# A change to a kernel

A Trainium2 kernel in Tile. Each change is traced through the code before it is run; then its result is given, and at the end why.

## The inputs

The reference program's inputs, by name, type and shape:

~~~text
L0_attn_x: float32 [16, 512, 128]
L0_attn_wave_w: float32 [16, 128]
L0_attn_wave_b: float32 [16]
L0_attn_kernel_w: float32 [512, 128]
L0_attn_kernel_b: float32 [512]
L0_attn_out_w: float32 [128, 128]
L0_ffn_w12: float32 [8, 512, 128]
L0_ffn_w3: float32 [8, 128, 256]
L0_ffn_gate_w: float32 [8, 128]
L0_c: float32 [16, 128]
L0_wmod: float32 [128, 768]
~~~

## The kernel

This version passes the check below. Parts that the changes do not touch are left out, as marked.

~~~python
from contextlib import ExitStack
import concourse.bass as bass
import concourse.tile as tile
from concourse import mybir
from concourse.masks import make_identity
from concourse._compat import with_exitstack
from concourse.ap import dram_disjoint_views
FP = mybir.dt.float32
BF = mybir.dt.bfloat16
F16 = mybir.dt.float16
I16 = mybir.dt.int16
I32 = mybir.dt.int32
U8 = mybir.dt.uint8
AF = mybir.ActivationFunctionType
ALU = mybir.AluOpType
AX = mybir.AxisListType
PSUM = bass.MemoryType.PSUM
B, L, C = 16, 512, 128
H, K = 8, 64
E, FF = 8, 256
P = 128
NT = L // P
BW = 8
NA = L // BW
NE = K + 1
NCOL = L + 2 * NE
FAR = 1.0e5
TIE = 2.0 ** -19
GRID = 32.0
LN_EPS = 1e-5
MIN_FREQ, MAX_FREQ = 1.0, 16.0
D = C // H
NQ = H // 2
GB = 4
NG = B // GB
NP = GB // 2
GR = GB * BW
PADB = 5
NSLOT = NA + 1
CL = 33
REG = B * L
MT = 512
NTL = B * L // MT + E - 2
SKIP = 2 * E * REG
SUB = 2.0 ** 18
# ... lines 46 to 63 left out
):
    nc = tc.nc
    V, S, G, T = nc.vector, nc.scalar, nc.gpsimd, nc.tensor
    def pool(name, bufs, **kw):
        return ctx.enter_context(tc.tile_pool(name=name, bufs=bufs, **kw))
# ... lines 69 to 72 left out
    ps_m = pool("ps_m", 3, space=PSUM)
    big = pool("big", 1)
    attn_scope = ExitStack()
    work = attn_scope.enter_context(tc.tile_pool(name="work", bufs=2))
    setup_scope = ExitStack()
    setup = setup_scope.enter_context(tc.tile_pool(name="setup", bufs=1))
    def vtile(name):
        return ps_v.tile([P, 2, L], FP, tag="v", name=name)
    def mtile(name):
        return ps_m.tile([P, L], FP, tag="m", name=name)
    def load(name, src, shape, eng=None):
        t = const.tile(shape, FP, name=name)
        (eng or nc.sync).dma_start(t, src)
        return t
    xrows = x.rearrange("b (a r) d -> (b a) (r d)", r=BW)
    def load_x(p):
        t = work.tile([P, BW, C], FP, tag="xin", name="xin")
        nc.sync.dma_start(t, xrows[p * P : (p + 1) * P].rearrange("p (r d) -> p r d", r=BW))
        return t
    c_sb = load("c_sb", cT, [P, B])
    xins = [load_x(0), load_x(1)]
    wm_sb = setup.tile([P, 6 * C], FP, tag="wm", name="wm_sb")
    nc.scalar.dma_start(wm_sb, wmod)
    kwr = setup.tile([P, H, K], FP, tag="kwr", name="kwr")
    nc.scalar.dma_start(kwr, kernel_wT.rearrange("c (h k) -> c h k", h=H))
    ident = const.tile([P, P], FP, name="ident")
    make_identity(nc, ident)
    sc = const.tile([P, B], FP, name="sc")
# ... lines 101 to 106 left out
    modr = setup.tile([B, 6, C], FP, tag="modr", name="modr")
    S.copy(modr.rearrange("b m c -> b (m c)"), gp[:, 0 : 6 * C])
    mod_d = dram.tile([B, 6, C], FP, name="mod_d")
    gsg = setup.tile([B, C], FP, tag="gsg", name="gsg")
# ... lines 111 to 120 left out
    def rstd(rs, var, src):
        t = src.tile(list(rs.shape), FP, tag="t", name="t")
        ve = src.tile(list(rs.shape), FP, tag="ve", name="ve")
# ... lines 124 to 134 left out
    class Work:
        def __init__(self, fn, lag=0, **cost):
            self.fn, self.lag, self.cost = fn, lag, cost
            if "pe" in cost:
                cost["bank"] = 1
    late, paced = [], []
    def later(fn):
        if paced:
            late.append(fn)
        else:
            fn()
    def flush():
        for fn in late:
            fn()
        late.clear()
    class Group:
        def __init__(self, g):
            self.g, self.rws, self.zcs, self.turned = g, {}, {}, 0
        def begin(self):
            self.hT = big.tile([P, GB, NA, BW], FP, tag="hT", name="hT", bufs=2)
            self.mv = work.tile([P, NP, BW, 2], FP, tag="mv", name="mv", bufs=1)
            self.u = [xins.pop(0) for _ in range(NP)]
            self.bc = []
            for p in range(NP):
                bc = work.tile([P, 2, C], FP, tag="bc1", name="bc")
# ... lines 160 to 166 left out
        def moments(self, p, h):
            st = work.tile([P, 2, 6], FP, tag="st", name="st")
            for k in range(2):
                r = 2 * h + k
                V.bn_stats(st[:, k, :], self.u[p][:, r, :])
                V.bn_aggr(self.mv[:, p, r, :], st[:, k, :])
        def root(self):
            self.rs = work.tile([P, NP, BW], FP, tag="rs1", name="rs", bufs=1)
            self.nb = work.tile([P, NP, BW], FP, tag="nb1", name="nb1", bufs=1)
            return rstd(self.rs, self.mv[:, :, :, 1], work)
        def shift(self):
            V.scalar_tensor_tensor(self.nb, self.mv[:, :, :, 0], -1.0, self.rs, ALU.mult, ALU.mult)
        def scale(self, p, h):
            for r in (2 * h, 2 * h + 1):
                S.activation(
                    self.u[p][:, r, :], self.u[p][:, r, :], AF.Identity,
                    bias=self.nb[:, p, r : r + 1], scale=self.rs[:, p, r : r + 1],
                )
        def modulate(self, p, h, k, eng=G):
            u = self.u[p][:, h * BW // 2 : (h + 1) * BW // 2]
            eng.tensor_tensor(
                u, u, self.bc[p][:, 1 - k : 2 - k, :].to_broadcast([P, BW // 2, C]),
                (ALU.mult, ALU.add)[k],
            )
        def store(self, p):
            u = self.u[p]
            z_d = zds[self.g, p] = dram.tile([2, NQ, L + BW, 2 * D], FP, name=f"z_d{self.g}_{p}")
            for n in range(2):
                ps = slice(n * NA, (n + 1) * NA)
                uq = u[ps].rearrange("a r (q d) -> a r q d", q=NQ)
                for q in range(NQ):
                    nc.sync.dma_start(
                        z_d[n, q, 0:L, :].rearrange("(a r) d -> a r d", r=BW), uq[:, :, q, :]
# ... lines 200 to 203 left out
        def turn(self, p, h):
            hr = BW // 2
            tp = mtile("htp").rearrange("p (r b a) -> p r b a", r=hr, b=2)
            for k in range(hr):
                T.transpose(
                    tp[:, k].rearrange("p b a -> p (b a)"), self.u[p][:, h * hr + k, :], ident
                )
            later(lambda: self.turned_by(tp, p, h))
        def turned_by(self, tp, p, h):
            hr = BW // 2
            for n in range(2):
                S.copy(
                    self.hT[:, 2 * p + n, :, h * hr : (h + 1) * hr],
                    tp[:, :, n, :].rearrange("p r a -> p a r"),
                )
            self.turned += 1
        def pieces(self, eng=G):
            two = [(p, h) for h in range(2) for p in range(NP)]
            out = [Work(self.begin)]
            for p in range(NP):
                out += [Work(lambda p=p, h=h: self.moments(p, h), dve=0.9) for h in range(4)]
            root = []
            out += [Work(lambda: root.extend(self.root()))]
            out += [Work(lambda: [root.pop(0)() for _ in range(4)], dve=0.9) for _ in range(3)]
            out += [Work(self.shift, dve=0.2)]
            out += [
                Work(lambda p=p, h=h: self.scale(p, h), act=0.6, lag=int(h == p == 0))
                for p in range(NP) for h in range(4)
            ]
            for k in range(2):
                out += [
                    Work(lambda p=p, h=h, k=k: self.modulate(p, h, k, eng), pool=1.3, lag=int(k == 0))
                    for p, h in two
                ]
            out += [Work(lambda p=p, h=h: self.turn(p, h), pe=0.7, act=1.3, lag=1) for p, h in two]
            out += [Work(lambda p=p: self.store(p)) for p in range(NP)]
            return out
        def waves(self):
            wt = mtile("wt")
            for b in range(GB):
                T.matmul(
                    wt[32 * b : 32 * b + 32], wv_sb[:, b % 2, :],
                    self.hT[:, b].rearrange("p c r -> p (c r)"), start=True, stop=True,
                    skip_group_check=True,
                )
            self.wr = work.tile([P, L], FP, tag="ev", name="wr", bufs=3)
            later(lambda: S.activation(self.wr, wt, AF.Identity, bias=wvb_sb))
        def gates(self):
            tp = mtile("wtp").rearrange("p (i t) -> p i t", i=NT)
            for i in range(NT):
                T.transpose(tp[:, i, :], self.wr[:, i * P : (i + 1) * P], ident)
            full = self.full = [P, GB * NT, H]
            self.f = work.tile(full, FP, tag="f", name="f", bufs=1)
            self.rf = work.tile(full, FP, tag="rf", name="rf", bufs=1)
            self.vl = work.tile(full, FP, tag="vl", name="vl", bufs=1)
            tv = tp.rearrange("p i (b k) -> p b i k", b=GB)
            later(lambda: S.activation(self.tokens(self.f), tv[:, :, :, 0:H], AF.Sigmoid))
            later(lambda: S.activation(self.tokens(self.vl), tv[:, :, :, H : 2 * H], AF.Tanh))
        def parts(self, o, step):
            return [prm[:, :, :, o + step * k : o + step * k + 2] for k in range(3)]
        def pairs(self, t):
            return t.rearrange("p t (q n) -> p t q n", n=2)
        def spacing(self):
            V.tensor_scalar(self.f, self.f, MAX_FREQ - MIN_FREQ, MIN_FREQ, ALU.mult, ALU.add)
            V.reciprocal(self.rf, self.f)
        def split(self, val, o, step):
            box = {}
            def first():
                parts, v = self.parts(o, step), self.pairs(val())
                rest = box["rest"] = work.tile([P, GB * NT, NQ, 2], FP, tag="split", name="rest", bufs=1)
                V.tensor_copy(parts[0], v)
                V.tensor_tensor(rest, v, parts[0], ALU.subtract)
            def second():
                parts, rest = self.parts(o, step), box["rest"]
                V.tensor_copy(parts[1], rest)
                V.tensor_tensor(rest, rest, parts[1], ALU.subtract)
                V.tensor_copy(parts[2], rest)
            return [Work(first, dve=0.5), Work(second, dve=0.8)]
        def tokens(self, t):
            return t.rearrange("p (b i) h -> p b i h", i=NT)
        def center(self, k):
            rfp, vcp = self.parts(R_RF, 4), self.parts(R_C, 4)
            if k == 0:
                rel = crel.unsqueeze(1).unsqueeze(3).to_broadcast([P, GB, NT, H])
                rest = self.rest = work.tile(self.full, FP, tag="split", name="rest", bufs=1)
# ... lines 289 to 293 left out
            if k == 1:
                rel = crel.unsqueeze(1).unsqueeze(3).to_broadcast([P, GB, NT, H])
                vc = self.vc = work.tile(self.full, FP, tag="vc", name="vc", bufs=1)
# ... lines 297 to 299 left out
            elif k == 2:
# ... lines 301 to 303 left out
                V.tensor_copy(vcp[1], self.pairs(rest))
            else:
                V.tensor_tensor(self.pairs(rest), self.pairs(rest), vcp[1], ALU.subtract)
                V.tensor_copy(vcp[2], self.pairs(rest))
        def rows(self, b):
            tp = mtile("rtp").bitcast(BF)[:, 0:L].rearrange("p (i t) -> p i t", i=NT)
            for i in range(NT):
                T.transpose(tp[:, i, :], prm[:, b * NT + i].rearrange("p q r -> p (q r)"), idb)
            rw = self.rws[b] = work.tile([P, L], BF, tag="rw", name="rw", bufs=2 * GB)
            later(lambda: S.copy(rw, tp.rearrange("p i t -> p (i t)")))
        def ends(self, b, k):
            if k == 0:
                za = self.za = work.tile([P, 2, 2, 32], FP, tag="za", name="za")
                for s, (c, r) in enumerate(((0, 0), (NA - 1, BW - 1))):
                    V.tensor_scalar(za[:, s], hm[:, s], self.hT[:, b, c, r : r + 1], None, ALU.mult)
                zc = self.zcs[b] = work.tile([P, 2, P], FP, tag="zc", name="zc", bufs=2 * GB)
# ... lines 320 to 326 left out
        def taps(self):
            out = [Work(self.waves, pe=1.3, act=0.7, lag=1), Work(self.gates, pe=0.7, act=0.6, lag=1)]
            out += [Work(self.spacing, dve=1.2, lag=1)]
            out += [
                Work(lambda: V.tensor_scalar(self.vl, self.vl, -1.0, 16.0, ALU.mult, ALU.add), dve=0.25)
            ]
            out += self.split(lambda: self.rf, R_RF, 4) + self.split(lambda: self.vl, R_L, 2)
            out += self.split(lambda: self.f, R_F, 2)
            out += [Work(lambda k=k: self.center(k), dve=0.85) for k in range(4)]
            for b in range(GB):
                out += [
                    Work(lambda b=b: self.ends(b, 0), dve=0.5, pool=0.3),
                    Work(lambda b=b: self.rows(b), pe=0.6, act=0.6, lag=int(b == 0)),
                    Work(lambda b=b: self.ends(b, 1), pe=0.3, act=0.5, lag=1),
                ]
            return out
    KW = (NA + 2) * GR
    KROWS = 2 * (K + 2 * PADB)
    kds = [dram.tile([KROWS, NA + 2, GR], FP, name=f"kd{k}") for k in range(2)]
    kts = [big.tile([P, NSLOT, 2, GR], FP, name=f"kt{k}") for k in range(2)]
    def kernel_values(gr, q, k):
        kd_ = kds[q % 2]
        kp = mtile("kp")
        T.matmul(
            kp, kw[:, q].rearrange("p k n -> p (k n)"),
            gr.hT[:, :, 16 * k : 16 * k + 16].rearrange("p b c r -> p c b r"), start=True, stop=True,
        )
        later(lambda: kernel_rows(kp, q, k))
    def kernel_rows(kp, q, k):
        kd_ = kds[q % 2]
        ev = work.tile([P, L], FP, tag="ev", name="ev", bufs=3)
        S.activation(ev, kp, AF.Identity, bias=kbc[:, q : q + 1])
        cols = slice(1 + 16 * k, 17 + 16 * k)
        nc.sync.dma_start(kd_[2 * PADB : KROWS - 2 * PADB, cols].rearrange("p c t -> p (c t)"), ev)
        for o, p0 in ((0, 0), (KROWS - 2 * PADB, P - 2)):
            nc.sync.dma_start(
                kd_[o : o + 2 * PADB, cols].rearrange("(k n) c t -> n k (c t)", n=2),
                ev[p0 : p0 + 2].unsqueeze(1).to_broadcast([2, PADB, L]),
            )
    def load_kernel(q, k):
        kd_, kt = kds[q % 2], kts[q % 2]
        m = min(4, NSLOT - 4 * k)
        s1, s0 = NA - 4 * k, NA - 4 * k - m + 1
        a0, a1 = max(0, s0 - NA // 2 - 2), min(NA - 1, s1 + NA // 2 + 1)
        row = 2 * (PADB + K // 2 + a0 - s1)
        src = bass.AP(
            kd_.tensor, kd_.offset + row * KW + s1 * GR,
            [[KW, 2 * (a1 - a0 + 1)], [2 * KW - GR, m], [1, 2 * GR]],
        )
        nc.sync.dma_start(
            kt[2 * a0 : 2 * a1 + 2, 4 * k : 4 * k + m].rearrange("p s n t -> p s (n t)"), src
        )
    NLOAD = (NSLOT + 3) // 4
    kw = const.tile([P, NQ, K, 2], FP, name="kw")
# ... lines 381 to 383 left out
    kbc = const.tile([P, NQ], FP, name="kbc")
    for n in range(2):
        nc.scalar.dma_start(
            kbc[n:P:2, :], kernel_b.rearrange("(q n k) -> n k q", q=NQ, n=2)[n]
        )
    zero = const.tile([P, 193], FP, name="zero")
# ... lines 390 to 400 left out
    for k in range(4):
        kernel_values(first, 0, k)
    for f in begin[-NP:]:
        f.fn()
    for k in range(NLOAD):
        load_kernel(0, k)
    idb = const.tile([P, P], BF, name="idb")
    V.tensor_copy(idb, ident)
    negn = const.tile([P, P], BF, name="negn")
    V.tensor_scalar(negn, ident, -SUB, None, ALU.mult)
    ones = const.tile([P, P], FP, name="ones")
    G.memset(ones, 1.0)
    wv_sb = const.tile([P, 2, 32], FP, name="wv_sb")
    wvb_sb = const.tile([P, 1], FP, name="wvb_sb")
# ... lines 415 to 425 left out
    toki = const.tile([P, NT], I32, name="toki")
    G.iota(toki, pattern=[[P, NT]], base=0, channel_multiplier=1)
    tok = const.tile([P, NT], FP, name="tok")
    V.tensor_copy(tok, toki)
    crel = const.tile([P, NT], FP, name="crel")
# ... lines 431 to 433 left out
    ow = const.tile([P, 2, C], FP, name="ow")
    for q in range(NQ):
        src = out_wT[q * 2 * D : (q + 1) * 2 * D, :]
        for k in range(2):
            o = 64 * (q % 2) + 32 * k
            nc.scalar.dma_start(ow[o : o + 32, q // 2, :], src)
    kd = const.tile([P, NQ, 2, 2, K // 2], FP, name="kd")
    dv = kd.rearrange("p q s n k -> p s q n k")
    sv = kwr.rearrange("p (q n) k -> p q n k", n=2)
    M = K // 2
# ... lines 444 to 447 left out
    bd = const.tile([P, NQ], FP, name="bd")
    bnx = const.tile([P, NQ], FP, name="bnx")
    G.memset(bnx, 0.0)
    bv = kernel_b.rearrange("(q n k) -> n k q", q=NQ, n=2)
    for s in range(2):
        for n in range(2):
# ... lines 454 to 457 left out
    R_RF, R_C, R_L, R_ONE, R_F, NR = 0, 2, 12, 18, 21, 32
    NV = BW + 1
    I_E, I_0, I_F = NV, NV + 1, NV + 2
    par = const.tile([P, 1], FP, name="par")
# ... lines 462 to 464 left out
    npar = const.tile([P, 1], FP, name="npar")
    V.tensor_scalar(npar, par, -1.0, 1.0, ALU.mult, ALU.add)
    hsel = const.tile([P, 2, 2 * D], FP, name="hsel")
    odd = setup.tile([P, 2], FP, tag="t1", name="odd")
# ... lines 469 to 477 left out
    pi = setup.tile([P, 1], mybir.dt.int32, tag="t2", name="pi")
    G.iota(pi, pattern=[[0, 1]], base=0, channel_multiplier=1)
    pf = setup.tile([P, 1], FP, tag="t3", name="pf")
    V.tensor_copy(pf, pi)
    s8 = setup.tile([P, 1], FP, tag="t11", name="s8")
    for o in range(0, P, 32):
        V.tensor_scalar(s8[o : o + 32], pf[o : o + 32], float(-o), 8.0, ALU.add, ALU.mult)
    a8 = setup.tile([P, 1], FP, tag="t12", name="a8")
    V.tensor_tensor(a8, pf, odd[:, 1:2], ALU.subtract)
    V.tensor_scalar(a8, a8, 4.0, None, ALU.mult)
    jt = setup.tile([P, NV], FP, tag="t4", name="jt")
    for r in range(NV):
        V.tensor_scalar(jt[:, r : r + 1], a8, float(r - L // 2), None, ALU.add)
    t1 = setup.tile([P, NV + 3, NR], FP, tag="t5", name="t1")
# ... lines 492 to 503 left out
    msk = setup.tile([P, 1], FP, tag="t6", name="msk")
    V.tensor_scalar(msk[0:64], s8[0:64], 248.0, None, ALU.is_equal)
    V.tensor_scalar(msk[64:P], s8[64:P], 0.0, None, ALU.is_equal)
    sg = setup.tile([P, 1], FP, tag="t7", name="sg")
    V.tensor_scalar(sg, msk, -1.0, 1.0, ALU.mult, ALU.add)
    V.tensor_scalar(sg[64:P], sg[64:P], -1.0, None, ALU.mult)
    ed = setup.tile([P, 1], FP, tag="t8", name="ed")
# ... lines 511 to 513 left out
    for qd in range(4):
# ... lines 515 to 517 left out
        V.memset(t1[ps, I_0, R_RF + n : R_L : 4], -float(L // 2))
        V.memset(t1[ps, I_0, R_C + n : R_L : 4], -1.0 if right else 1.0)
        vals = (-GRID, GRID + 32.0, TIE) if right else (GRID, -GRID, -TIE)
        for k, val in enumerate(vals):
            V.memset(t1[ps, I_E : I_0 + 1, R_ONE + k : R_ONE + k + 1], val)
    nm = setup.tile([P, 1], FP, tag="t9", name="nm")
# ... lines 524 to 531 left out
    t4 = setup.tile([P, NV + 3, NQ, NR], BF, tag="t10", name="t4")
    V.tensor_copy(t4, t1.unsqueeze(2).to_broadcast([P, NV + 3, NQ, NR]))
    vt = const.tile([P, NV + 3, P], BF, name="vt")
    for o in range(0, NV + 3, 4):
# ... lines 536 to 539 left out
    hm = const.tile([P, 2, 2, 32], FP, name="hm")
# ... lines 541 to 543 left out
    prm = const.tile([P, GB * NT, NQ, NR], BF, name="prm")
# ... lines 545 to 548 left out
    for k in range(4):
        kernel_values(first, 1, k)
    setup_scope.close()
    cell = attn_scope.enter_context(tc.tile_pool(name="cell", bufs=2))
    lo_t = dram.tile([E * REG, 2 + C], FP, name="lo_d")
    hi_t = dram.tile([E * REG, 3 * C + 2], FP, name="hi_d")
    yh_t = dram.tile([E * REG, C], FP, name="yh_d")
# ... lines 556 to 558 left out
    def fill(t, width):
        m = MT * width // P
        w = next(d for d in range(193, 0, -1) if m % d == 0)
        def piece(e):
            nc.sync.dma_start(
                t[e * REG : e * REG + MT, :].rearrange("(p i) w -> p (i w)", i=NT).rearrange(
                    "p (j k) -> p j k", k=w),
                zero[:, 0:w].unsqueeze(1).to_broadcast([P, m // w, w]),
            )
        return [lambda e=e: piece(e) for e in range(E)]
    tri = const.tile([P, P], BF, name="tri")
    G.memset(tri, 1.0)
    G.affine_select(tri, tri, pattern=[[1, P]], compare_op=ALU.is_gt, fill=0.0, base=0, channel_multiplier=-1)
    oneb = const.tile([P, P], BF, name="oneb")
    G.memset(oneb, 1.0)
    regi = const.tile([P, 2, E], I32, name="regi")
    G.iota(regi, pattern=[[0, 2], [REG, E]], base=0, channel_multiplier=0)
    reg0 = const.tile([P, 2, E], FP, name="reg0")
    V.tensor_copy(reg0, regi)
    run = const.tile([P, 2, E], FP, name="run")
    V.tensor_copy(run, reg0)
    def counting(name, n, step, base):
        t = const.tile([P, n], I32, name=name + "i")
        G.iota(t, pattern=[[step, n]], base=base, channel_multiplier=0)
        f = const.tile([P, n], FP, name=name)
        V.tensor_copy(f, t)
        return f
# ... lines 586 to 588 left out
    rpi = const.tile([P, NT], I32, name="rpi")
    G.iota(rpi, pattern=[[1, NT]], base=0, channel_multiplier=NT)
    rp = const.tile([P, NT], FP, name="rp")
    V.tensor_copy(rp, rpi)
    def load_z(g, q, b):
        zi = cell.tile([P, BW + 1, 2 * D], FP, tag="zi", name="zi", bufs=4)
        src = zds[g, b // 2][b % 2, q]
        for n in range(2):
            zn = zi[n:P:2]
            nc.sync.dma_start(zn[:, 0:BW, :], src[0:L].rearrange("(a r) d -> a r d", r=BW))
            nc.sync.dma_start(
                zn[:, BW : BW + 1, :],
                src[BW : L + BW].rearrange("(a r) d -> a r d", r=BW)[:, 0:1, :],
            )
        return zi
    def mask_z(zi):
        dz = cell.tile([P, BW, 2 * D], FP, tag="dz", name="dz", bufs=4)
        return [
            lambda: G.tensor_tensor(zi, zi, hsel[:, 0:1, :].to_broadcast([P, BW + 1, 2 * D]), ALU.mult),
            lambda: G.tensor_tensor(dz, zi[:, 1 : BW + 1], zi[:, 0:BW], ALU.subtract),
        ], (zi[:, 1 : BW + 1], dz)
    ENDS = ((0, 0), (1, NA - CL))
    class Cells:
        def __init__(self, gr, q, p):
            self.gr, self.q, self.p = gr, q, p
            self.clip = [None, None]
        def load(self):
            self.zi = [load_z(self.gr.g, self.q, 2 * self.p + n) for n in range(2)]
        def mask(self, k):
            if k == 0:
                made = [mask_z(zi) for zi in self.zi]
                self.zt = [m[1] for m in made]
                self.masks = [f for m in made for f in m[0]]
            self.masks[k]()
        def begin(self):
            self.rw = [self.gr.rws[2 * self.p + n] for n in range(2)]
            self.prev, self.ready = None, []
        def row_group(self, n):
            o = 32 * ((self.q + 2 * n) % NQ)
            return slice(o, o + 32)
        def values(self, j):
            v = self.v = vtile("v")
            for n in range(2):
                g = self.row_group(n)
                T.matmul(v[:, n, :], vt[g, j, :], self.rw[n][g], start=True, stop=True)
            self.new = None
            if j < BW:
                n8 = cell.tile([P, 2, L], U8, tag="n8", name="n8", bufs=3)
                S.activation(n8, v, AF.Relu)
                self.new = cell.tile([P, 2, L], I16, tag="nk", name="nk", bufs=3)
                G.tensor_scalar(self.new, n8, 64.0, 64.0, ALU.mult, ALU.add)
        def kernel(self, j):
            kt = kts[self.q % 2]
            if j == 0:
                self.kc = cell.tile([P, 2, L], FP, tag="kc", name="kc", bufs=1)
                half, r0, nr = 0, 0, BW
            else:
                half, r0, nr = 1, j - 1, 1
            src = kt[:, NSLOT - 1 - (1 - half) : NSLOT - (1 - half), half, 2 * self.p * BW + r0]
# ... lines 648 to 652 left out
        def subtract(self, j):
            prev, self.prev = self.prev, self.new
            if j:
                for n in range(2):
                    T.matmul(
                        self.v[:, n, :], negn, prev[:, n, :].bitcast(F16), start=False, stop=True,
                        skip_group_check=True,
                    )
        def taps(self, j):
            if j == 0:
                return
            v, r = self.v, j - 1
            w = cell.tile([P, 2, L], FP, tag="w", name="w")
            V.scalar_tensor_tensor(w, v, -0.5, self.kc, ALU.is_gt, ALU.mult)
            xx = cell.tile([P, 2, L], FP, tag="xx", name="xx")
            V.scalar_tensor_tensor(xx, v, TIE + 0.5, w, ALU.add, ALU.mult)
            self.ready.append((r, w, xx))
        def contract(self):
            r, w, xx = self.ready.pop(0)
            if r == 0:
                self.y = ps_y.tile([P, L], FP, tag="y", name="y")
            for k, m in ((1, xx), (0, w)):
                for n in range(2):
                    o = 64 * k + 32 * n
                    T.matmul(
                        self.y[o : o + 32], self.zt[n][k][:, r, :], m[:, n, :], start=(r == 0),
                        stop=(r == BW - 1), skip_group_check=True,
                    )
        def clip_count(self, n):
            b, q, g = 2 * self.p + n, self.q, self.row_group(n)
            N = CL * BW
# ... lines 684 to 697 left out
        def clip_out(self, n, ce, ck, kc):
            q, N = self.q, CL * BW
            cn = cell.tile([P, 2, N], I32, tag="cn", name="cn")
            S.activation(cn[:, 0], ce, AF.Relu)
            S.activation(cn[:, 1], ck, AF.Relu)
            kb = cell.tile([P, N], FP, tag="kb", name="kb", bufs=1)
            S.activation(kb, kc, AF.Identity, bias=bd[:, q : q + 1])
            self.clip[n] = (cn, kb)
        def clip_weight(self, n):
            cn, kb = self.clip[n]
            ct = cell.tile([P, CL * BW], FP, tag="ct", name="ct", bufs=1)
            V.scalar_tensor_tensor(ct, cn[:, 0], 32.0, cn[:, 1], ALU.min, ALU.min)
            wc = cell.tile([P, CL * BW], FP, tag="wc", name="wc")
            V.tensor_tensor(wc, kb, ct, ALU.mult)
            self.clip[n] = wc
        def clip_add(self):
            for s, c0 in ENDS:
                for n in range(2):
                    zc = self.gr.zcs[2 * self.p + n]
                    T.matmul(
                        self.y[32 * n : 32 * n + 32, BW * c0 : BW * (c0 + CL)],
                        zc[:, s, self.q * 2 * D : (self.q + 1) * 2 * D],
                        self.clip[n], start=False, stop=False, skip_group_check=True,
                    )
        def take(self):
            ys = self.ys = cell.tile([P, L], FP, tag="ys", name="ys", bufs=1)
            S.copy(ys, self.y)
        def finish(self, eng=G):
            fp = mtile("fp")
            for n in range(2):
                g = self.row_group(n)
                for o in (32 * n, 64 + 32 * n):
                    T.matmul(
                        fp[o : o + 32], vt[g, I_F, o : o + 32], self.rw[n][g], start=True, stop=True,
                        skip_group_check=True,
                    )
            later(lambda: self.times(fp, eng))
        def times(self, fp, eng):
            fs = cell.tile([P, L], FP, tag="fs", name="fs", bufs=1)
            S.copy(fs, fp)
            yg = self.yg = cell.tile([P, L], FP, tag="yg", name="yg", bufs=2)
            eng.tensor_tensor(yg, self.ys, fs, ALU.mult)
        def keep(self):
            self.y_d = dram.tile([P, L], FP, name=f"y_d{self.gr.g}_{self.q}_{self.p}")
            nc.sync.dma_start(self.y_d, self.yg)
    P_LO, S_HI, H2, X1, GB2, P_HI, TOK = 0, 1, 2, 2 + C, 2 + 2 * C, 2 + 3 * C, 3 + 3 * C
    WROW = 4 + 3 * C
    class Dispatch:
        def __init__(self, gr, cs, w=None):
            self.cs, self.w = cs, w
            self.b0 = gr.g * GB + 2 * cs[0].p
            self.po = [None, None]
        def begin(self):
            if self.w is None:
                self.w = [work.tile([P, NT, WROW], FP, tag="wrow", name="wrow", bufs=4) for _ in range(2)]
            self.gb = work.tile([P, 2, C], FP, tag="gb", name="gb", bufs=1)
            self.yl, self.xt = [], []
            for n in range(2):
                b = self.b0 + n
                t = work.tile([P, NT, C], FP, tag="xt", name="xt", bufs=2)
# ... lines 758 to 763 left out
                self.yl.append([cell.tile([P, L], FP, tag="yl", name="yl", bufs=4) for _ in range(2)])
                for q in range(NQ - 1):
                    self.rows_of(n, q, self.cs[q].y_d)
        def rows_of(self, n, q, src):
            for k in range(2):
                o, i = 64 * (q % 2) + 32 * k, 64 * k + 32 * n
                nc.sync.dma_start(self.yl[n][q // 2][o : o + 32], src[i : i + 32])
        def load_last(self):
            for n in range(2):
                self.rows_of(n, NQ - 1, self.cs[-1].yg)
        def load_rest(self):
            for n in range(2):
                self.rows_of(n, NQ - 1, self.cs[-1].y_d)
            self.load_shift()
        def load_shift(self):
            self.bc = []
            for m in range(2):
                b = self.b0 + m
                bc = work.tile([P, 2, C], FP, tag="bc", name="bc2")
                nc.sync.dma_start(bc, mod_d[b : b + 1, 3:5, :].to_broadcast([P, 2, C]))
                self.bc.append(bc)
# ... lines 785 to 799 left out
        def add(self, n, eng=G):
            x1 = self.w[n][:, :, X1:GB2]
            eng.tensor_tensor(x1, x1, self.xt[n], ALU.add)
        def moments(self, n, h):
            if n == h == 0:
                self.mv = work.tile([P, 2 * NT, 2], FP, tag="mv2", name="mv2", bufs=1)
            st = work.tile([P, 2, 6], FP, tag="st", name="st2")
            for k in range(2):
                i = 2 * h + k
                V.bn_stats(st[:, k, :], self.w[n][:, i, X1:GB2])
                V.bn_aggr(self.mv[:, n * NT + i, :], st[:, k, :])
        def root(self):
            self.rs = work.tile([P, 2 * NT], FP, tag="rs", name="rs2")
            self.nb = work.tile([P, 2 * NT], FP, tag="nb", name="nb", bufs=1)
            return rstd(self.rs, self.mv[:, :, 1], work)
        def shift(self):
            V.scalar_tensor_tensor(self.nb, self.mv[:, :, 0], -1.0, self.rs, ALU.mult, ALU.mult)
        def scale(self, n):
            w = self.w[n]
            for i in range(NT):
                k = n * NT + i
                S.activation(
                    w[:, i, H2:X1], w[:, i, X1:GB2], AF.Identity, bias=self.nb[:, k : k + 1],
                    scale=self.rs[:, k : k + 1],
                )
        def modulate(self, n, k, eng=G):
            h2, bc = self.w[n][:, :, H2:X1], self.bc[n]
            eng.tensor_tensor(
                h2, h2, bc[:, 1 - k : 2 - k, :].to_broadcast([P, NT, C]), (ALU.mult, ALU.add)[k]
            )
        def transpose(self, n):
            if n == 0:
                self.hT = work.tile([P, 2, L], FP, tag="h2T", name="h2T", bufs=1)
            tp = mtile("ntp").rearrange("p (i t) -> p i t", i=NT)
            for i in range(NT):
                T.transpose(tp[:, i, :], self.w[n][:, i, H2:X1], ident)
            later(lambda: S.copy(self.hT[:, n, :], tp.rearrange("p i t -> p (i t)")))
        def scores(self):
            sp = mtile("sp")[:, 0 : 2 * NT * E].rearrange("p (i e) -> p i e", e=E)
            for k in range(2 * NT):
                n, i = divmod(k, NT)
                T.matmul(
                    sp[:, k, :], self.hT[:, n, i * P : (i + 1) * P], gt_sb, start=True, stop=True
                )
            self.s = work.tile([P, 2 * NT, E], FP, tag="s", name="s", bufs=1)
            later(lambda: S.copy(self.s, sp))
        def ranks(self, k):
# ... lines 847 to 849 left out
            if k == 0:
                ge = cell.tile([P, n2 * E * E], FP, tag="ge", name="ge", bufs=1)
# ... lines 852 to 858 left out
            elif k == 2:
                row = self.row = work.tile([P, n2, E], FP, tag="row", name="rowsum", bufs=1)
                V.tensor_reduce(row, self.ge, AX.X, ALU.add)
            else:
                col = self.col = work.tile([P, n2, E], FP, tag="col", name="colsum", bufs=1)
                V.tensor_reduce(col, self.ge.rearrange("p i e f -> p i f e"), AX.X, ALU.add)
        def pick(self):
            n2, row, col = 2 * NT, self.row, self.col
            full = [P, n2, E]
            V.tensor_tensor(row, row, col, ALU.subtract)
            top = self.top = work.tile(full, FP, tag="top", name="top", bufs=1)
            V.tensor_tensor(top, row, xm5.unsqueeze(1).to_broadcast(full), ALU.is_lt)
            V.tensor_tensor(col, top, k8.unsqueeze(1).to_broadcast(full), ALU.mult)
            mx = work.tile([P, n2, 1], FP, tag="mx", name="mx", bufs=1)
            V.tensor_reduce(mx, col, AX.X, ALU.max)
            oh = self.oh = work.tile([P, n2, 2, E], FP, tag="oh", name="oh", bufs=1)
            V.tensor_tensor(oh[:, :, 0, :], col, mx.to_broadcast(full), ALU.is_equal)
            V.tensor_tensor(oh[:, :, 1, :], top, oh[:, :, 0, :], ALU.subtract)
        def shares(self):
            oh, n2 = self.oh, 2 * NT
            self.ob = work.tile([P, n2, 2 * E], BF, tag="ob", name="ob", bufs=1)
            V.tensor_copy(self.ob, oh.rearrange("p i s e -> p i (s e)"))
            ms = self.ms = work.tile([P, n2, 2, E], FP, tag="ms", name="ms", bufs=1)
            V.tensor_tensor(ms, oh, self.s.unsqueeze(2).to_broadcast([P, n2, 2, E]), ALU.mult)
            sc2 = work.tile([P, n2, 2], FP, tag="sc2", name="sc2", bufs=1)
            V.tensor_reduce(sc2, ms, AX.X, ALU.add)
            self.df = work.tile([P, n2, 1], FP, tag="df", name="df", bufs=1)
# ... lines 886 to 890 left out
        def count(self):
            ob, k2 = self.ob, 2 * E
            rk = mtile("rk")
            for n in range(2):
                o = n * (NT + 1) * k2
                for i in range(NT):
                    for k in range(i + 1):
                        T.matmul(
                            rk[:, o + i * k2 : o + i * k2 + k2], tri if k == i else oneb,
                            ob[:, n * NT + k, :], start=(k == 0), stop=(k == i),
                            skip_group_check=True,
# ... lines 902 to 908 left out
            self.rk = work.tile([P, m], FP, tag="rk", name="rks", bufs=1)
            later(lambda: S.copy(self.rk, rk[:, 0:m]))
        def places(self, k):
# ... lines 912 to 921 left out
            elif k == 2:
                V.tensor_tensor(sl, sl, self.oh, ALU.mult)
                pl = self.pl = work.tile([P, 2 * NT, 2], FP, tag="pl", name="pl", bufs=1)
                V.tensor_reduce(pl, sl, AX.X, ALU.add)
                self.at = big.tile([P, 2, 2 * NT], I32, tag="at", name="at", bufs=2)
                V.tensor_copy(self.at.rearrange("p s i -> p i s"), pl)
            else:
                for n in range(2):
                    w = self.w[n]
# ... lines 931 to 938 left out
        def put(self, k, s):
            name, o, m = (("lo", P_LO, 2 + C), ("hi", H2, 3 * C + 2))[s]
            n, i = divmod(k, NT)
            G.indirect_dma_start(
                views[name][self.b0 * NT + k],
                bass.IndirectOffsetOnAxis(ap=self.at[:, s, k : k + 1], axis=0),
                self.w[n][:, i, o : o + m], None,
            )
        def make(self, last=False):
            e = (V, G) if last else (G, G)
            def two(f, lag=0, **cost):
                return [Work(lambda: f(0), lag, **cost), Work(lambda: f(1), 0, **cost)]
            root = []
            out = [
                Work(lambda n=n, k=k: self.multiply(n, k), 6 * int(n == k == 0), pe=0.8, dve=0.4)
                for n in range(2) for k in range(2)
            ]
            out += [Work(lambda: self.add(0, e[0]), 1, pool=1.1), Work(lambda: self.add(1, e[1]), pool=1.1)]
            out += [
                Work(lambda n=n, h=h: self.moments(n, h), int(n == h == 0), dve=0.9)
                for n in range(2) for h in range(2)
            ]
            out += [Work(lambda: root.extend(self.root()))]
            out += [Work(lambda: [root.pop(0)() for _ in range(4)], dve=0.9) for _ in range(3)]
            out += [Work(self.shift, dve=0.2)]
            out += two(self.scale, 1, act=1.2)
            for k in range(2):
                out += two(lambda n, k=k: self.modulate(n, k, e[0]), 1 - k, pool=1.1)
            return out
        def sort(self):
            out = [Work(lambda n=n: self.transpose(n), 1 - n, pe=0.7, act=0.6) for n in range(2)]
            out += [Work(self.scores, 1, pe=1.0, act=0.2)]
            out += [
                Work(lambda k=k: self.ranks(k), int(k == 0), dve=(0.7, 0.7, 0.7, 1.0)[k]) for k in range(4)
            ]
            out += [Work(self.pick, dve=1.1), Work(self.shares, dve=1.0, act=0.8)]
            out += [Work(self.count, 1, pe=1.2, act=0.3)]
            out += [
                Work(lambda k=k: self.places(k), int(k == 0), dve=(0.5, 0.5, 0.9, 0.8)[k]) for k in range(4)
            ]
            return out
        def puts(self):
            return [
                Work(lambda k=k, s=s: self.put(k, s), int(k == s == 0), pool=1.3)
                for s in range(2) for k in range(2 * NT)
            ]
    wx = {}
    def load_w12():
        t = kts[0].rearrange("p s n t -> p (s n t)")
        wx[0] = t[:, 0 : E * 2 * FF].rearrange("p (e f) -> p e f", e=E)
        nc.sync.dma_start(wx[0], w12T)
    def load_w3():
        t = big.tile([P, GB, NA, BW], FP, tag="hT", name="w3_sb", bufs=2)
        wx[1] = t.rearrange("p b c r -> p (b c r)").rearrange("p (e f) -> p e f", e=E)
        nc.sync.dma_start(wx[1], w3T.rearrange("p e n c -> p e (n c)"))
    tab = const.tile([P, 2, 2, NTL], I32, name="tab")
    sk = const.tile([P, 2, NTL], FP, name="sk")
    def tile_table():
        def small(name, shape, dt=FP):
            n = 1
            for k in shape[1:]:
                n *= k
            t = cell.tile([P, L], dt, tag="yg", name=name) if n > 64 else const.tile(shape, dt, name=name)
            return t[:, 0:n].rearrange(
                *{3: ("p (a b) -> p a b",), 4: ("p (a b c) -> p a b c",)}[len(shape)],
                **dict(zip("abc", shape[1:-1])),
            ) if n > 64 else t
        cnt = small("cnt", [P, 2, E])
        V.tensor_tensor(cnt, run, reg0, ALU.subtract)
# ... lines 1008 to 1037 left out
        V.tensor_scalar(bs, bs, -float(MT), 0.0, ALU.add, ALU.max)
        V.tensor_tensor(bs, bs, sk, ALU.min)
        V.tensor_tensor(sk, sk, bs, ALU.subtract)
        V.scalar_tensor_tensor(bs, ef, float(REG), bs, ALU.mult, ALU.add)
        V.tensor_copy(tab[:, :, 0, :], bs)
        V.tensor_copy(tab[:, :, 1, :], ef)
    filling = fill(lo_t, 2 + C) + fill(hi_t, 3 * C + 2) + fill(yh_t, C)
    ET = mybir.EngineType
    IN_ORDER = {ET.PE, ET.Activation, ET.DVE, ET.Pool, ET.SP}
    NS = BW + 1
    groups = [first] + [Group(g) for g in range(1, NG)]
    order = [(g, q, p) for g in range(NG) for q in range(NQ) for p in range(NP)]
    cs = [Cells(groups[g], q, p) for g, q, p in order]
    by = dict(zip(order, cs))
    PER = NQ * NP * NS
    total = len(cs) * NS
    class Line:
        def __init__(self):
            self.items, self.last = [], -9
        def step(self, s, room):
            while self.items:
                w = self.items[0]
                if s - self.last < w.lag or any(room[e] <= 0 for e in w.cost):
                    return
                self.items.pop(0)
                w.fn()
                for e, t in w.cost.items():
                    room[e] -= t
                self.last = s
        def drain(self, until=lambda: False):
            while self.items and not until():
                self.items.pop(0).fn()
                flush()
    preparing, making, sorting, putting = Line(), Line(), Line(), Line()
    room = dict(bank=0, pe=0.0, dve=0.0, act=0.0, pool=0.0)
    begun, put_out = [], []
    def rows_job(g, p):
        d = Dispatch(groups[g], [by[g, q, p] for q in range(NQ)])
        def begin():
            n = len(begun) - 1
            making_done = lambda: len(put_out) >= n
            sorting.drain(making_done)
            if not making_done():
                raise AssertionError
            putting.drain()
            begun.append(d)
            d.begin()
            d.load_rest()
        def sort():
            sorting.items += d.sort() + [Work(lambda: (putting.items.extend(d.puts()), put_out.append(d)))]
        making.items += [Work(begin)] + d.make() + [Work(sort)]
    def between(s):
        u, i = divmod(s, NS)
        c, (g, q, p) = cs[u], order[u]
        t = s % (NP * NS)
        m = g * NQ + q
        more = 0.8 if g == NG - 1 else 0.0
        for e, k in dict(pe=1.2, dve=1.0 if i else 3.2, act=1.8 if i else 1.3, pool=2.1).items():
            k += more
            room[e] = min(room[e] + k, k)
        room["bank"] = 3
        def fixed(fn, **cost):
            fn()
            for e, k in cost.items():
                room[e] -= k
        if u > 0:
            if i == 1:
                fixed(cs[u - 1].take, act=0.6)
            elif i == 2:
                fixed(cs[u - 1].finish, bank=1, pe=0.4, act=0.6, pool=1.3)
            elif i == 4:
                cs[u - 1].keep()
        if i in (3, 5):
            fixed(lambda: c.clip_count((i - 3) // 2), bank=3, pe=1.2, act=1.3)
        if i in (5, 7):
            fixed(lambda: c.clip_weight((i - 5) // 2), dve=0.8)
        elif i == 8:
            fixed(c.clip_add, pe=1.1)
        if u + 1 < len(cs):
            if i == 2:
                cs[u + 1].load()
            elif i >= 5:
                fixed(lambda: cs[u + 1].mask(i - 5), pool=0.9)
        if m + 1 < NG * NQ and 1 <= t <= 12:
            for k in range(NLOAD * (t - 1) // 12, NLOAD * t // 12):
                load_kernel((m + 1) % NQ, k)
        if m + 2 < NG * NQ and t in (11, 13, 15, 17):
            gn, qn = divmod(m + 2, NQ)
            preparing.drain(lambda: groups[gn].turned == 2 * NP)
            fixed(lambda: kernel_values(groups[gn], qn, (t - 11) // 2), bank=1, pe=0.9, act=0.7)
        if s % PER == 0 and g + 1 < NG:
            preparing.drain()
            xins.extend([load_x((g + 1) * NP + n) for n in range(NP)])
            preparing.items += groups[g + 1].pieces() + groups[g + 1].taps()
            preparing.last = s + 2
        if i in (1, 4, 7) and filling and s > 2 * NS:
            filling.pop(0)()
        if g and s % PER == 6:
            rows_job(g - 1, 0)
            rows_job(g - 1, 1)
        if u == len(cs) - 1:
            if i == 4:
                making.drain()
                rows_job(g, 0)
                making.step(s, room)
                making.last -= 3
                load_w12()
            room.update(pe=3.0, dve=2.0, act=3.0, pool=4.0)
        for line in (putting, preparing, sorting, making):
            line.step(s, room)
        if s % PER == PER - 1:
            preparing.drain()
    with tc.manual_schedule(engines=IN_ORDER):
        paced.append(True)
        cs[0].load()
        for k in range(4):
            cs[0].mask(k)
        for s in range(total + 2):
            u, i = divmod(s, NS)
            if s < total:
                if i == 0:
                    cs[u].begin()
                cs[u].values(i)
            if s >= 2 and (s - 2) % NS:
                cs[(s - 2) // NS].contract()
            if s < total:
                cs[u].subtract(i)
                cs[u].kernel(i)
                flush()
                between(s)
                cs[u].taps(i)
        flush()
        paced.clear()
        cs[-1].take()
        cs[-1].finish(V)
        making.drain()
        sorting.drain()
        krow = kts[1].rearrange("p s n t -> p (s n t)")[:, 0 : 2 * NT * WROW]
        krow = krow.rearrange("p (n i k) -> p n i k", n=2, i=NT)
        d = Dispatch(groups[-1], [by[NG - 1, q, NP - 1] for q in range(NQ)], [krow[:, 0], krow[:, 1]])
        d.begin()
        d.load_last()
        d.load_shift()
        putting.drain()
        for w in d.make(True) + d.sort():
            w.fn()
# ... lines 1184 to 1187 left out
    attn_scope.close()
    moe = pool("moe", 2)
    out_v = dram_disjoint_views(out, NTL * NT)
    def front(ph, k):
        width = (2 + C, 3 * C + 2)[ph]
        at = nc.sync.value_load(tab[0:1, ph, 0, k : k + 1], min_val=0, max_val=E * REG - MT)
        row = moe.tile([P, NT, width], FP, tag=f"row{ph}", name=f"row{ph}", bufs=(4, 6)[ph])
# ... lines 1195 to 1198 left out
        if ph:
            yl = moe.tile([P, NT, C], FP, tag="yl", name="yl2", bufs=3)
            nc.sync.dma_start(yl, yh_t[bass.ds(at, MT), :].rearrange("(p i) w -> p i w", i=NT))
        e = S.value_load(tab[0:1, ph, 1, k : k + 1], min_val=0, max_val=E - 1)
        wc = moe.tile([P, 2 * FF + FF // P * C], FP, tag="wcp", name="wcp", bufs=3)
# ... lines 1204 to 1206 left out
    def turn(t):
        o = H2 if t["ph"] == 0 else 0
        tp = mtile("ntp").rearrange("p (i t) -> p i t", i=NT)
        for i in range(NT):
            T.transpose(tp[:, i, :], t["row"][:, i, o : o + C], ident)
        t["hT"] = moe.tile([P, MT], FP, tag="h2", name="h2")
        S.copy(t["hT"], tp.rearrange("p i t -> p (i t)"))
    def hidden(t, n):
        wc, hT = t["wc"], t["hT"]
        if n == 0:
            t["hid"] = moe.tile([P, 2, MT], FP, tag="hid", name="hid")
        hp = vtile("hp")
        for m in range(2):
            o = m * FF + n * P
            T.matmul(hp[:, m, :], wc[:, o : o + P], hT, start=True, stop=True)
        sl = moe.tile([P, MT], FP, tag="fs", name="sl")
        S.activation(sl, hp[:, 0, :], AF.Silu)
        V.tensor_tensor(t["hid"][:, n, :], sl, hp[:, 1, :], ALU.mult)
    def output(t):
        wc, hid = t["wc"], t["hid"]
        po = t["po"] = mtile("po").rearrange("p (i d) -> p i d", i=NT)
        for i in range(NT):
            for n in range(FF // P):
                o = 2 * FF + n * C
                T.matmul(
                    po[:, i, :], hid[:, n, i * P : (i + 1) * P], wc[:, o : o + C],
                    start=(n == 0), stop=(n == FF // P - 1),
                )
    def put_out(t):
# ... lines 1236 to 1238 left out
        o = moe.tile(full, FP, tag="o", name="o", bufs=3)
        V.tensor_tensor(o, po, row[:, :, c0 : c0 + 1].to_broadcast(full), ALU.mult)
        sk_ = moe.tile([P, NT, 1], FP, tag="skp", name="skp")
# ... lines 1242 to 1244 left out
        at = moe.tile([P, NT, 1], I32, tag="to", name="to", bufs=4)
# ... lines 1246 to 1252 left out
        for i in range(NT):
            dst = out_v[k * NT + i].rearrange("b l d -> (b l) d") if ph else views["yh"][k * NT + i]
            G.indirect_dma_start(
                dst, bass.IndirectOffsetOnAxis(ap=at[:, i, :], axis=0), o[:, i, :], None,
                bounds_check=(E * REG - 1, B * L - 1)[ph], oob_is_err=False,
            )
    tiles = [(ph, k) for ph in range(2) for k in range(NTL)]
    with tc.manual_schedule(engines={ET.PE, ET.Activation, ET.DVE, ET.Pool}):
        cur, old = front(*tiles[0]), None
        turn(cur)
        for n in range(len(tiles) + 1):
            nxt = front(*tiles[n + 1]) if n + 1 < len(tiles) else None
            if cur:
                hidden(cur, 0)
# ... lines 1267 to 1298 left out
):
# ... lines 1300 to 1320 left out
    args = [
        nc.dram_tensor(k, v.shape, mybir.dt.from_np(v.dtype), kind="ExternalInput").ap()
        for k, v in arrays.items()
    ]
    args.append(nc.dram_tensor("out_0", (B, L, C), FP, kind="ExternalOutput").ap())
# ... lines 1326 to 1330 left out
~~~

## The check

Each version is built for the chip and then run in the instruction-level simulator with its race detector on. The run must end, and the outputs must be finite and agree with the reference within bounds. A version can fail by a data race, a semaphore race, a deadlock, NaN or inf, wrong values, a read of memory that it has not written, or a refusal by the build. The simulator fills memory that was never written with NaN and refuses most reads of bytes that still belong to an earlier tile. Tile gives a tile its slot at its first write; tiles of one tag take their slots in the order in which the code first writes them, while other ready work may be reordered; a deadlock over slots is found when the kernel is built. The race detector takes semaphore waits and drains, with what follows from them, as order. Queue order serves between TensorE's matmuls and transposes, except in the row-tile case below; on another engine it does not order a compute instruction's write after an earlier compute instruction's read, whatever the distance. It also counts as data races, when nothing orders them, two engines on one PSUM bank and 32-partition quadrant, reads included; two matmuls from different row tiles of one tiling mode into one bank and quadrant; and two Pool instructions in which different Q7 cores both read or both write the same 16 partitions, the cores being counted from each operand's start partition. A wait on an engine's compute instruction covers its earlier compute instructions. Most reads of SBUF or PSUM bytes last written under another tensor's name are refused, padding included.

## Change 1, to the kernel above

~~~diff
--- before.py
+++ after.py
@@ -1047,6 +1047,8 @@
     NS = BW + 1
     groups = [first] + [Group(g) for g in range(1, NG)]
     order = [(g, q, p) for g in range(NG) for q in range(NQ) for p in range(NP)]
+    order[-3], order[-2] = order[-2], order[-3]
+    ENDING = NG * NQ - 2
     cs = [Cells(groups[g], q, p) for g, q, p in order]
     by = dict(zip(order, cs))
     PER = NQ * NP * NS
@@ -1118,13 +1120,15 @@
                 cs[u + 1].load()
             elif i >= 5:
                 fixed(lambda: cs[u + 1].mask(i - 5), pool=0.9)
-        if m + 1 < NG * NQ and 1 <= t <= 12:
-            for k in range(NLOAD * (t - 1) // 12, NLOAD * t // 12):
+        n = 12 if m < ENDING else 8
+        if m + 1 < NG * NQ and 1 <= t <= n and u < len(cs) - 2:
+            for k in range(NLOAD * (t - 1) // n, NLOAD * t // n):
                 load_kernel((m + 1) % NQ, k)
-        if m + 2 < NG * NQ and t in (11, 13, 15, 17):
+        ts = (11, 13, 15, 17) if m + 2 <= ENDING else (4, 6, 7, 8)
+        if m + 2 < NG * NQ and t in ts:
             gn, qn = divmod(m + 2, NQ)
             preparing.drain(lambda: groups[gn].turned == 2 * NP)
-            fixed(lambda: kernel_values(groups[gn], qn, (t - 11) // 2), bank=1, pe=0.9, act=0.7)
+            fixed(lambda: kernel_values(groups[gn], qn, ts.index(t)), bank=1, pe=0.9, act=0.7)
         if s % PER == 0 and g + 1 < NG:
             preparing.drain()
             xins.extend([load_x((g + 1) * NP + n) for n in range(NP)])
@@ -1135,14 +1139,13 @@
         if g and s % PER == 6:
             rows_job(g - 1, 0)
             rows_job(g - 1, 1)
+        if u == len(cs) - 2 and i == 4:
+            making.drain()
+            rows_job(g, 0)
         if u == len(cs) - 1:
-            if i == 4:
-                making.drain()
-                rows_job(g, 0)
-                making.step(s, room)
-                making.last -= 3
+            if i == 2:
                 load_w12()
-            room.update(pe=3.0, dve=2.0, act=3.0, pool=4.0)
+            room.update(pe=2.0, dve=2.0, act=3.0, pool=4.0)
         for line in (putting, preparing, sorting, making):
             line.step(s, room)
         if s % PER == PER - 1:
~~~

### Trace

1. The diff in order.
 - `order[-3]` and `order[-2]` swap, and `ENDING = NG * NQ - 2`. This alters which cell runs when, and so `kts[q % 2]`, `kds[q % 2]`, `by` and `y_d`.
 - `load_kernel` runs over `n` steps (12 or 8) and is guarded by `u < len(cs) - 2`. It touches `kts` and `kds`.
 - `ts` picks the steps of `kernel_values`. It touches tags "m" and "ev", and `kds`.
 - `rows_job(g, 0)` moves from the last cell to the one before it, at i = 4. It touches tags wrow, yl, xt, gb and bc.
 - `load_w12()` moves to i = 2 of the last cell and writes `kts[0]`. The `pe` room becomes 2.0.

2. Sizes: NG = 4, NQ = 4, NP = 2, NS = 9, PER = 72, 32 cells, total = 288, NLOAD = (65 + 3) // 4 = 17, ENDING = 14. Before, cells 28 to 31 were (3,2,0), (3,2,1), (3,3,0), (3,3,1). Now they are (3,2,0), (3,3,0), (3,2,1), (3,3,1). Their `m` is 14, 15, 14, 15, and `t = s % 18` is 0-8, 9-17, 0-8, 9-17. `cs` and `by` are both built from `order` after the swap, so the two agree.

3. Does `kts[1]` hold q = 3 when cell 29 starts at s = 261? Cell 28 has m = 14, n = 8. At t = 1, k covers 0..1. At t = 4, 17*3//8 = 6 to 17*4//8 = 8 gives k = 6, 7. At t = 8, 17*7//8 = 14 to 17 gives k = 14, 15, 16. All 17 pieces are emitted by s = 260, before `cs[29].kernel(0)`. The previous readers of `kts[1]` are cells 26 and 27 (q = 1), whose `kernel(8)` is emitted at s = 251, before the first load at s = 253. Tile therefore sees write-after-read and read-after-write in the right direction.

4. Does `kts[0]` keep q = 2 for cell 30? It is loaded at m = 13 with n = 12, t = 1..12, as before (cells 26 and 27). Cells 29 and 31 have m = 15, so `m + 1 < 16` is false. Cell 30 has m = 14, but `u < 30` is false, so no second load of q = 3 appears. Cell 30 reads q = 2 untouched, and `kts[1]` keeps q = 3 for cell 31.

5. Does `kds[1]` hold q = 3 in time? For m = 13, `m + 2 = 15 <= 14` is false, so `ts = (4, 6, 7, 8)`, all in cell 26. `ts.index(t)` gives 0, 1, 2, 3, so all four column blocks are made once. In cell 27, t is 9 to 17, so none is repeated. The last `kernel_rows` is emitted by `flush()` at s = 243, well before s = 253. The older content, q = 1, was read by loads at m = 12, t = 1..12, in cells 24 and 25, so nothing still unread is overwritten. For m = 12, 14 <= 14 keeps (11, 13, 15, 17), which fills `kds[0]` before its loads start in cell 26. The read side uses `bass.AP` on the same tensor, in the form it had before.

6. Can the three "m" slots lock up at the new steps? `clip_count` takes three at i = 3 and 5. The new calls are at i = 4, 6, 7, 8 and `finish` is at i = 2, so none shares a step with them. Each `kp` is evacuated by the next `flush()`, before the following `between`. `fixed` lowers `bank` from 3 to 2, so the lines add at most two. Tag "ev" has three buffers; the SP DMAs that free an old one are already emitted when `S.activation(ev, ...)` waits. Group 3 has its `hT` by then, since `turned == 4` was met earlier.

7. Is everything that job (3,0) reads already kept? At u = 30, i = 4, s = 274, the `u > 0` branch first runs `cs[29].keep()`, and cell 29 is (3,3,0). (3,2,0) is cell 28, kept at s = 265. `load_rest` then reads `by[3,3,0].y_d`, which exists. Had the cells kept the old order, this `y_d` would be missing; the swap supplies it.

8. Slots for that job. `making.drain()` finishes job 5's multiplies and modulates and appends its sort. In `begin`, six are begun, so n = 5. `sorting.drain` runs until `put_out` has 5, which is reachable because job 4's closing work is in `sorting`, and then `putting.drain()` runs. The two wrow slots of job 4 are then free. yl (4), xt (2), gb (1) and bc (2) belong to job 5's finished making. `at` has two buffers: job 6 takes job 4's slot, and the final job takes job 5's after the final `putting.drain()`. The assertion cannot fire.

9. Job 6 multiplies can start at s = 280, i = 1, by the lag of 6. With `pe` = 2.0 and bank 3, three can go in that step if sorting takes nothing, and the fourth at i = 2, before `clip_count` at i = 3. Each is charged a bank. The body of `multiply` is left out, so whether it holds a bank over two calls is not shown; the printed accounting is the same one that earlier jobs follow at arbitrary phases. If job 6 finishes making inside the loop, its sort enters `sorting`, and the drains after the loop finish it before the last job's sort. `places` therefore keeps the job order for `run`.

10. `load_w12()` at u = 31, i = 2, s = 281. The last user of `kts[0]` is now cell 30, whose `kernel(8)` is emitted at s = 278. Cell 31 uses `kts[1]`. The DMA follows all printed readers in program order, and Tile gives it their waits. The middle lines of `kernel` and `clip_count` are left out, but the `kt` in `kernel` is chosen by the current cell's q. 4096 of 4160 elements are written, as before. `krow` still uses `kts[1]` only after the loop.

11. The final Dispatch reads `by[3,q,1]`. (3,2,1) is cell 30, kept at s = 283; (3,3,1) is cell 31, whose `yg` comes from `finish(V)`. `cs[-1]` is still (3,3,1), so `load_last` matches.

12. New neighbours on TensorE: q alternates 2, 3, 2, 3, so `row_group` changes between cells. A `v` slot is rewritten only after its ScalarE and VectorE readers, whose waits cover the earlier matmuls, so row tiles do not meet in a bank. Within `finish`, n = 0 writes quadrants 0 and 2, and n = 1 writes quadrants 1 and 3. The check counts matmuls from different row tiles of one tiling mode as a race only within one bank and quadrant.

13. Names: `n` and `ts` are local to `between`. The comprehension over `n` has its own scope, and the lambda with `ts.index(t)` runs at once. No tile grows.

14. Weighing: no fault is found. The riskiest new access is cell 30's read of `kts[0]` between the reordered loads and `load_w12`. It is closed on one side because m = 14 loads only q = 3, into `kts[1]`, and m = 15 loads nothing, and on the other by `load_w12` standing in cell 31. What remains is the unseen body of `multiply` against the three "m" slots. The forecast is a pass.

Verdict before the run: it passes the check (chance of passing: 87 in 100).

### Result

The version passed the check.

## Why change 1 passed

A near version deadlocked:

~~~text
DeadlockException: Deadlock detected!
Tile kp_8877 (needed by I-8878, InstMatmult from kernel.py::350) is waiting for a slot of tag 'm' of pool 'ps_m' (bufs=3); all of that tag's slots are held by ce_8866, ck_8867, kc_8868.
If the tiles on a line above must be live at the same time, raise bufs= for their tag or give some of them another tag.
  line 1329, in kernel: with tile.TileContext(nc) as tc:
~~~

From that version to this one:

~~~diff
--- before.py
+++ after.py
@@ -1125,9 +1125,9 @@
             for k in range(NLOAD * (t - 1) // n, NLOAD * t // n):
                 load_kernel((m + 1) % NQ, k)
-        t0 = 11 if m + 2 <= ENDING else 3
-        if m + 2 < NG * NQ and t in range(t0, t0 + 8, 2):
+        ts = (11, 13, 15, 17) if m + 2 <= ENDING else (4, 6, 7, 8)
+        if m + 2 < NG * NQ and t in ts:
             gn, qn = divmod(m + 2, NQ)
             preparing.drain(lambda: groups[gn].turned == 2 * NP)
-            fixed(lambda: kernel_values(groups[gn], qn, (t - t0) // 2), bank=1, pe=0.9, act=0.7)
+            fixed(lambda: kernel_values(groups[gn], qn, ts.index(t)), bank=1, pe=0.9, act=0.7)
         if s % PER == 0 and g + 1 < NG:
             preparing.drain()
~~~

The tight place is tag 'm' of pool `ps_m`, which has 3 slots. `fixed(lambda: c.clip_count((i - 3) // 2), bank=3, pe=1.2, act=1.3)` uses all three at `i in (3, 5)`. While `paced` is set, `later` only queues readers, and `flush()` runs before the next `between`. A `kp` matmul in the same `between` would therefore wait for slots whose releasing reads come later in the program.

The near version had `t0 = 3`, giving t = 3, 5, 7, 9. For m = 13, t = 3 is i = 3 of cell 26. There `clip_count` runs first, then `kernel_values`, called through `fixed`, which charges the bank but never tests it. The message shows this state: `kp_8877` waits while `ce_8866, ck_8867, kc_8868` hold every slot.

`ts = (4, 6, 7, 8)` avoids i = 3 and 5, and `ts.index(t)` still yields blocks 0 to 3. The older steps 11, 13, 15, 17 are i = 2, 4, 6, 8, which protected the passing kernel. At i = 2, `finish` and `kp` together take two slots.

The deciding rule, that a tile needs a free slot of its tag at its first write, is stated by the check and shown by the message. The build failure left no program for a chip; the new version on a chip is not run.

The trace in hindsight. The forecast was right. Step 6 decided it: it listed `clip_count` at i = 3 and 5, the new calls at i = 4, 6, 7, 8, and the evacuation by the next `flush()`. Steps 3 to 5 closed the loads and the four column blocks, and their counts hold on recounting. Step 9 rested partly on the omitted body of `multiply`, and step 10 on omitted lines of `kernel` and `clip_count`. The pass settles both doubts for the build and the simulated run only.

To carry over. To carry over: when a fixed call that takes a slot is moved to another step of a paced loop, list the slots of its tag already taken in that step, and check that a slot is left for the new first write or that their readers are emitted before it, because a charge through `fixed` does not hold the call back.
